# A change to a kernel

A Trainium2 kernel in raw Bass. Each change is traced through the code before it is run; then its result is given, and at the end why.

## The inputs

From the reference program:

~~~python
kernel_name = 'mk_recurrent_d1_jaxref_r8_6585af'
_drawn_inputs = setup_inputs
def setup_inputs(seed: int=0):
    np.random.seed(seed)
    _w = jnp.asarray
    def _L0_attn_setup():
        import jax, jax.numpy as jnp
        import numpy as np
        B, N, D_MODEL, H, D_HEAD = (1, 256, 128, 16, 64)
        A0, A1, LIM = (1.0, 1.0, 1.0)
        def _fastmax_causal_p1(q, k, v):
            qn = jnp.max(jnp.linalg.norm(q, axis=-1), axis=-1)[..., None, None]
            kn = jnp.max(jnp.linalg.norm(k, axis=-1), axis=-1)[..., None, None]
            q = LIM * q / qn
            k = LIM * k / kn
            n = q.shape[2]
            kv = jnp.cumsum(k[..., :, None] * v[..., None, :], axis=2)
            num = A0 * jnp.cumsum(v, axis=2) + A1 * jnp.einsum('bhnd,bhnde->bhne', q, kv)
            ksum = jnp.cumsum(k, axis=2)
            den = A0 * jnp.arange(1, n + 1, dtype=q.dtype) + A1 * jnp.einsum('bhnd,bhnd->bhn', q, ksum)
            return num / den[..., None]
        key = jax.random.key(seed)
        ks = jax.random.split(key, 6)
        s = 1.0 / np.sqrt(D_MODEL).astype(np.float32)
        return {'X': jax.random.normal(ks[0], (B, N, D_MODEL), jnp.float32), 'Wq': jax.random.normal(ks[1], (H * D_HEAD, D_MODEL), jnp.float32) * s, 'Wk': jax.random.normal(ks[2], (H * D_HEAD, D_MODEL), jnp.float32) * s, 'Wv': jax.random.normal(ks[3], (H * D_HEAD, D_MODEL), jnp.float32) * s, 'Wo': jax.random.normal(ks[4], (D_MODEL, H * D_HEAD), jnp.float32) * s, 'bo': jnp.zeros((D_MODEL,), jnp.float32)}
    _L0_attn_in = _L0_attn_setup()
    def _L0_ffn_setup():
        import jax, jax.numpy as jnp
        import numpy as np
        DIM = 128
        HIDDEN = 384
        SCALE = 1.0 / 127.0
        def _dequant(w_int, dtype):
            return w_int.astype(dtype) * jnp.asarray(SCALE, dtype)
        key = jax.random.key(seed)
        k_x, k_g, k_u, k_d = jax.random.split(key, 4)
        x = jax.random.normal(k_x, (4, 256, DIM), dtype=jnp.float32)
        w_gate = jax.random.randint(k_g, (HIDDEN, DIM), -127, 128, dtype=jnp.int32)
        w_up = jax.random.randint(k_u, (HIDDEN, DIM), -127, 128, dtype=jnp.int32)
        w_down = jax.random.randint(k_d, (DIM, HIDDEN), -127, 128, dtype=jnp.int32)
        return {'x': x, 'w_gate': w_gate, 'w_up': w_up, 'w_down': w_down}
    _L0_ffn_in = _L0_ffn_setup()
    _d = {'L0_attn_X': _L0_attn_in['X'], 'L0_attn_Wq': _L0_attn_in['Wq'], 'L0_attn_Wk': _L0_attn_in['Wk'], 'L0_attn_Wv': _L0_attn_in['Wv'], 'L0_attn_Wo': _L0_attn_in['Wo'], 'L0_attn_bo': _L0_attn_in['bo'], 'L0_ffn_w_gate': _L0_ffn_in['w_gate'], 'L0_ffn_w_up': _L0_ffn_in['w_up'], 'L0_ffn_w_down': _L0_ffn_in['w_down']}
    _x0 = _d['L0_attn_X']
    _d['L0_attn_X'] = jax.random.normal(jax.random.fold_in(jax.random.key(seed), 1), (16, 512, 128), dtype=_x0.dtype)
    del _x0
    return _d
def setup_inputs(seed=0):
    import zlib
    import numpy as np
    out = dict(_drawn_inputs(seed))
    spreads = {'L0_attn_bo': (0.0, 0.1)}
    factors = {}
    for name, (base, spread) in spreads.items():
        noise = np.random.default_rng([zlib.crc32(name.encode()), seed]).standard_normal(out[name].shape)
        drawn = base * np.exp(spread * noise) if base else spread * noise
        out[name] = jnp.asarray(drawn.astype(out[name].dtype))
    for name, factor in factors.items():
        out[name] = (out[name] * factor).astype(out[name].dtype)
    return out
~~~

## The kernel

This version passes the check below. Parts that the changes do not touch are left out, as marked.

~~~python
from contextlib import ExitStack
import concourse.bass as bass
from concourse import mybir
ALU = mybir.AluOpType
ACT = mybir.ActivationFunctionType
AX = mybir.AxisListType
F32 = mybir.dt.float32
F32R = mybir.dt.float32r
F16 = mybir.dt.float16
BF16 = mybir.dt.bfloat16
I32 = mybir.dt.int32
P = 128
DH = 64
# ... lines 14 to 29 stand in the diff
    FF = WgT.shape[1]
    C = N // P
    NP = HD // P
    NF = FF // P
    NH = 2 * NP
    HH = HD // 2
    assert D == P and N == C * P and C == 4 and NP == 8 and NF == 3
    x_dram = X.rearrange("b (c p) d -> b p c d", p=P)
    out_dram = out.rearrange("b (c p) d -> b p c d", p=P)
    with ExitStack() as ctx:
        def sb(name, shape, dt=F32):
            return ctx.enter_context(nc.sbuf_tensor(name, shape, dt))
        def pb(name):
            return ctx.enter_context(nc.psum_tensor(name, [P, 512], F32))
        def sem(name):
            return ctx.enter_context(nc.semaphore(name))
        wq = sb("wq", [P, HD])
        wk = sb("wk", [P, HD])
# ... lines 48 to 50 left out
        wg_i = sb("wg_i", [P, FF], I32)
        wu_i = sb("wu_i", [P, FF], I32)
        wd_i = sb("wd_i", [P, NF, D], I32)
        wg = sb("wg", [P, FF])
        wu = sb("wu", [P, FF])
        wd = sb("wd", [P, NF, D])
        wv_s = sb("wv_s", [P, HD])
        wo_s = sb("wo_s", [P, NP, D])
        wq_p = [sb(f"wq_{x}", [P, HD], F16) for x in ("hi", "lo")]
        wk_p = [sb(f"wk_{x}", [P, HD], F16) for x in ("hi", "lo")]
        wv_p = [sb(f"wv_{x}", [P, HD], F16) for x in ("hi", "lo")]
        wo_p = [sb(f"wo_{x}", [P, NP, D], F16) for x in ("hi", "lo")]
        wg_p = [sb(f"wg_{x}", [P, FF], F16) for x in ("hi", "lo")]
        wu_p = [sb(f"wu_{x}", [P, FF], F16) for x in ("hi", "lo")]
        wd_p = [sb(f"wd_{x}", [P, NF, D], F32R) for x in ("hi", "lo")]
        wq_sq = sb("wq_sq", [P, HD], BF16)
        wk_sq = sb("wk_sq", [P, HD], BF16)
        qk_total = sb("qk_total", [P, 2])
        qk_exp = sb("qk_exp", [P, 2], I32)
        qk_biased = sb("qk_biased", [P, 2], I32)
# ... lines 71 to 76 stand in the diff
        exp_biased = sb("exp_biased", [P, NP], I32)
        exp_half = sb("exp_half", [P, NP], I32)
        exp_down = sb("exp_down", [P, NP], I32)
        scale_down = sb("scale_down", [P, NP], I32)
        scale_up = sb("scale_up", [P, NP], I32)
        down_diag = sb("down_diag", [P, NP, P], F32R)
        wo_sq = sb("wo_sq", [P, NP, D], BF16)
        wo_t = sb("wo_t", [P, NP, D])
        col_sq = sb("col_sq", [P, D])
        col_exp = sb("col_exp", [P, D], I32)
        col_biased = sb("col_biased", [P, D], I32)
        col_half = sb("col_half", [P, D], I32)
        col_exp_down = sb("col_exp_down", [P, D], I32)
        col_down = sb("col_down", [P, D], I32)
        col_diag = sb("col_diag", [P, D])
        out_down = sb("out_down", [P, 1])
        out_up = sb("out_up", [P, 1], I32)
# ... lines 94 to 99 stand in the diff
        chunk_pick = sb("chunk_pick", [P, 3, P], F16)
        chunk_count = sb("chunk_count", [P, 1])
        lo_rows = sb("lo_rows", [P, 1])
        causal = sb("causal", [P, P])
        head_sum = sb("head_sum", [P, 32])
        norm_pick = sb("norm_pick", [P, 4])
        head_rows = sb("head_rows", [P, P])
        minus_half = sb("minus_half", [P, C])
# ... lines 108 to 137 left out
        q_hi = sb("q_hi", [P, 3, N], F16)
        q_lo = sb("q_lo", [P, 3, N], F16)
        k_hi = sb("k_hi", [P, 2, N], F16)
        k_lo = sb("k_lo", [P, 2, N], F16)
# ... lines 142 to 145 left out
        state_lo = sb("state_lo", [P, 3, VE], F16)
        weights = sb("weights", [P, 2, C, P])
        w_hi = sb("w_hi", [P, 2, C, P], F16)
# ... lines 149 to 155 stand in the diff
        o_lo = sb("o_lo", [P, 2, C, 2, DH], F16)
        oT_hi = sb("oT_hi", [P, 2, C, P], F16)
        oT_lo = sb("oT_lo", [P, 2, C, P], F16)
        b_s_both = ctx.enter_context(nc.psum_tensor("b_s", [P, 2, 512], F32))
# ... lines 160 to 164 left out
        b_y = pb("b_y")
        def o_bank(h):
            return b_s_both[:, h, 0:C * VE].rearrange("p (c e) -> p c e", c=C)
        def q_bank(n):
            return b_s_both[:, 0] if n == 1 else b_q[:, :]
        def k_bank(n):
            return b_s_both[:, 1] if n == 1 else b_k[:, :]
        first_banks = (b_x[:, :], b_y[:, :], b_x[:, :], b_y[:, :])
# ... lines 173 to 179 left out
        ffn_in = sem("ffn_in")
# ... lines 181 to 186 left out
        qk_sq_ready = sem("qk_sq_ready")
        qk_sq_ps = sem("qk_sq_ps")
# ... lines 189 to 194 stand in the diff
        down_ps = sem("down_ps")
        wv_scaled = sem("wv_scaled")
        wo_scaled = sem("wo_scaled")
        wo_sq_ready = sem("wo_sq_ready")
        col_sq_ps = sem("col_sq_ps")
        col_step = sem("col_step")
        wo_t_ready = sem("wo_t_ready")
        out_scale_ready = sem("out_scale_ready")
        ffn_scaled = sem("ffn_scaled")
        wq_hi_ready = sem("wq_hi_ready")
        wq_lo_ready = sem("wq_lo_ready")
        wk_hi_ready = sem("wk_hi_ready")
        wk_lo_ready = sem("wk_lo_ready")
        wv_hi_ready = sem("wv_hi_ready")
        wv_lo_ready = sem("wv_lo_ready")
        ffn_hi_ready = sem("ffn_hi_ready")
# ... lines 211 to 214 left out
        pool_const = sem("pool_const")
        zero_fill = sem("zero_fill")
        rows_filled = sem("rows_filled")
        rows_ready = sem("rows_ready")
        v_filled = sem("v_filled")
# ... lines 220 to 242 left out
        norms_ps = sem("norms_ps")
        norm_max_ready = sem("norm_max_ready")
# ... lines 245 to 250 stand in the diff
        k_hi_ready = sem("k_hi_ready")
        k_lo_ready = sem("k_lo_ready")
# ... lines 253 to 285 left out
        halves = [slice(i * HH, (i + 1) * HH) for i in range(2)]
        TURNS = 2 * 16
        PAIRS = NB * NP
        def some(count):
            return count > 0
# ... lines 291 to 368 left out
        def _(pool):
            pool.memset(minus_half[:, :], -0.5).then_inc(fill_ready, 1)
            pool.memset(ones_b[:, :], 1.0).then_inc(fill_ready, 1)
            pool.memset(ident[:, :], 0.0).then_inc(zero_fill, 1)
            pool.memset(causal[:, :], 1.0).then_inc(zero_fill, 1)
            pool.memset(head_sum[:, :], 0.0).then_inc(zero_fill, 1)
# ... lines 375 to 381 stand in the diff
                               pattern=[[1, P]], channel_multiplier=-1).then_inc(pool_const, 1)
            def ln_rstd_of(b):
# ... lines 384 to 393 stand in the diff
                if some(2 * u):
                    pool.wait_ge(o_ps, 2 * u)
                pool.tensor_tensor(w_lo[:, h], weights[:, h], w_hi[:, h], ALU.subtract).then_inc(w_lo_ready[h], 1)
            def outputs_lo(u):
# ... lines 398 to 400 left out
                pool.tensor_tensor(o_lo[:, u % 2], o[:, u % 2], o_hi[:, u % 2], ALU.subtract)\
                    .then_inc(o_lo_ready, 1)
            def hidden_lo(b, f):
                pool.wait_ge(hid_hi_ready, b * NF + f + 1)
                pool.tensor_tensor(hid_lo[:, f, :], hidden[:, (b * NF + f) % 2], hid_hi[:, f, :].bitcast(F32),
                                   ALU.subtract).then_inc(hid_lo_ready, 1)
            def rows_lo(b):
# ... lines 408 to 411 left out
                pool.tensor_tensor(xs_lo[:, :, :], xn[:, :, :], xs_hi[:, :, :], ALU.subtract).then_inc(xs_lo_ready, 1)
            def scale_gate(b):
# ... lines 414 to 417 left out
                pool.tensor_tensor(gate_up[:, :], gate[:, :], out_up[:, :].bitcast(F32).to_broadcast([P, N]), ALU.mult)\
                    .then_inc(gate_up_ready, 1)
            pool.wait_ge(fill_ready, 2)
            ln_rstd_of(0)
# ... lines 422 to 431 stand in the diff
                    pool.affine_select(out=cols, in_=cols, compare_op=ALU.not_equal, fill=1.0, base=-h,
                                       pattern=[[0, DH]], channel_multiplier=1).then_inc(pool_const, 1)
            pool.wait_ge(pool_const, 16)
            groups = before_chunk[:, :, :].rearrange("p c (g r) -> p c g r", g=4)
            for c in range(3):
                pool.memset(groups[:, c, :, c:3], 1.0).then_inc(pool_const, 1)
            pool.memset(ones_r[:, :].bitcast(F32), 1.0).then_inc(pool_const, 1)
            pool.memset(v_hi[:, :, :, :, DH:VE], 1.0).then_inc(v_filled, 1)
            pool.memset(v_lo[:, :, :, :, DH:VE], 0.0).then_inc(v_filled, 1)
# ... lines 441 to 461 left out
            for par in range(2):
                pool.tensor_copy(vs[:, par, :, DH:DH + 1],
                                 chunk_count[:, :].rearrange("p (h o) -> p h o", o=1).to_broadcast([P, NH, 1]))\
                    .then_inc(rows_ready, 1)
# ... lines 466 to 477 stand in the diff
            pool.tensor_tensor(wo_s[:, :, :], wo[:, :, :],
                               scale_up[:, :].bitcast(F32).rearrange("p (t o) -> p t o", o=1).to_broadcast([P, NP, D]),
                               ALU.mult).then_inc(wo_scaled, 1)
# ... lines 481 to 491 stand in the diff
                        outputs_lo(u - 1)
                    split_weights(u, 0)
                    if u + 2 < PAIRS:
                        invert_norms(u + 2)
                        split_weights(u, 1)
                    if t == 0 and not first:
# ... lines 498 to 502 left out
                    if first and t == 1:
                        pool.wait_ge(wo_hi_ready, 1)
                        pool.tensor_tensor(wo_p[1][:, :, :], wo_t[:, :, :], wo_p[0][:, :, :],
                                           ALU.subtract).then_inc(wo_lo_ready, 1)
# ... lines 507 to 510 left out
        def _(pe):
            def split_product(out_ps, stationary, moving, start=True, stop=True):
                (s_hi, s_lo), (m_hi, m_lo) = stationary, moving
                pe.matmul(out_ps, s_hi, m_hi, start=start, stop=False, skip_group_check=True)
                pe.matmul(out_ps, s_hi, m_lo, start=False, stop=False, skip_group_check=True)
                return pe.matmul(out_ps, s_lo, m_hi, start=False, stop=stop, skip_group_check=True)
            def tile(parts, t):
# ... lines 518 to 526 stand in the diff
                pe.wait_ge(wv_hi_ready, half)
                pe.wait_ge(wv_lo_ready, half)
            def ffn_weights(count):
                pe.wait_ge(ffn_hi_ready, count)
# ... lines 531 to 541 stand in the diff
            def values(b, half, c, bank):
                split_product(bank, tile((x_hi[b % 2], x_lo[b % 2]), c), [w[:, halves[half]] for w in wv_p])\
                    .then_inc(v_ps, 1)
            def norms(n):
                pe.wait_ge(q_sq_ready, n + 1)
                pe.wait_ge(k_sq_ready, n + 1)
                if some(n):
                    pe.wait_ge(norm_sq_ready, n)
                for g in range(4):
                    sq = (q_sq, k_sq)[g // 2]
                    mm = pe.matmul(norms_ps_view[32 * g:32 * g + 32], head_sum[:, :],
                                   sq[:, (g % 2) * (N // 2):(g % 2 + 1) * (N // 2)], start=True, stop=True)
                mm.then_inc(norms_ps, 1)
# ... lines 555 to 558 left out
            def states(u, half, pair, v_count):
                pe.wait_ge(k_tok_in[u % 2], TURNS * (u // 2 + 1))
                pe.wait_ge(v_lo_ready, v_count)
                for j in range(3):
                    for p, (k_part, v_part) in enumerate(((0, v_hi), (0, v_lo), (1, v_hi))):
                        for h in range(2):
                            moving = v_part[:, half, j, 2 * pair + h, :].rearrange("p (o e) -> p o e", o=1)
                            mm = pe.matmul(st_ps[h * DH:(h + 1) * DH, j:3],
# ... lines 567 to 569 left out
                                           skip_group_check=True)
                mm.then_inc(state_ps, 1)
            def scores(u):
# ... lines 573 to 576 left out
                for c in range(C):
                    cols = slice(c * P, (c + 1) * P)
                    for p, (k_part, q_part) in enumerate(((k_hi, q_hi), (k_hi, q_lo), (k_lo, q_hi))):
                        for h in range(2):
                            rows = slice(h * DH, (h + 1) * DH)
                            mm = pe.matmul(b_s_both[:, h, cols], k_part[rows, u % 2, cols], q_part[rows, u % 3, cols],
# ... lines 583 to 602 left out
            def attend_own(u, h, half, pair):
                pe.wait_ge(w_lo_ready[h], u + 1)
                for c in range(C):
                    for p, (w_part, v_part) in enumerate(((w_hi, v_hi), (w_hi, v_lo), (w_lo, v_hi))):
                        mm = pe.matmul(o_bank(h)[:, c], w_part[:, h, c], v_part[:, half, c, 2 * pair + h, :],
# ... lines 608 to 626 left out
            def ffn_down(b):
                for f in range(NF):
                    pe.wait_ge(hid_hi_ready, b * NF + f + 1)
                    pe.wait_ge(hid_lo_ready, b * NF + f + 1)
                    mm = split_product(b_n[:, :], [w[:, f, :] for w in wd_p], (hid_hi[:, f, :], hid_lo[:, f, :]),
                                       start=(f == 0), stop=(f == NF - 1))
                mm.then_inc(ffn_ps, 1)
            def turn_xn():
                pe.wait_ge(xn_ready, 1)
                for c in range(C):
                    mm = pe.transpose(b_x[:, c * P:(c + 1) * P], xn[:, c, :], ident[:, :])
                mm.then_inc(xnT_ps, 1)
            def sum_xn(b):
                pe.wait_ge(xs_hi_ready, b + 1)
                pe.wait_ge(xs_lo_ready, b + 1)
                for i, part in enumerate((xs_hi, xs_lo)):
                    for c in range(3):
                        mm = pe.matmul(b_t[:, 0:P], part[:, c, :], before_chunk[:, c, :],
                                       start=(i == 0 and c == 0), stop=(i == 1 and c == 2), skip_group_check=True)
                mm.then_inc(xc_ps, 1)
# ... lines 647 to 651 left out
            def turn_mixed(b):
                pe.wait_ge(mixed_ready, b + 1)
                for c in range(C):
                    mm = pe.transpose(b_t[:, c * P:(c + 1) * P], mixed[:, c * P:(c + 1) * P], ident[:, :])
# ... lines 656 to 664 left out
            for t in range(NP):
                mm = pe.matmul(b_y[:, t:t + 1], wv_sq[:, t * P:(t + 1) * P], ones_b[:, 0:1], start=True, stop=True,
                               skip_group_check=True)
            mm.then_inc(row_sq_ps, 1)
            pe.wait_ge(pool_const, 1)
            turn_xn()
            for i, w_sq in enumerate((wq_sq, wk_sq)):
                pe.wait_ge(qk_sq_ready, i + 1)
                for half in range(2):
# ... lines 674 to 696 stand in the diff
                pe.wait_ge(v_lo_ready, c - 1)
                values(0, 0, c, first_banks[c])
            sum_values(0, 0)
            pe.wait_ge(rows_ready, 3)
            def scale_of_columns():
                pe.wait_ge(wo_sq_ready, 1)
                for t in range(NP):
                    mm = pe.matmul(b_y[:, 0:P], ones_b[:, :], wo_sq[:, t, :], start=(t == 0), stop=(t == NP - 1),
                                   skip_group_check=True)
                mm.then_inc(col_sq_ps, 1)
            def body(b, first, last):
                for t in range(NP):
                    u = b * NP + t
                    n = u + 2
# ... lines 711 to 718 stand in the diff
                    scores(u)
                    if t in (1, 3, 5):
# ... lines 721 to 723 left out
                    if t == 0 and not first:
# ... lines 725 to 776 left out
                    attend_own(u, 1, half, pair)
# ... lines 778 to 780 left out
            for c in range(C):
                mm = pe.transpose(b_q[:, c * P:(c + 1) * P], o[:, (PAIRS - 1) % 2, c].rearrange("p h e -> p (h e)"),
                                  ident[:, :])
# ... lines 784 to 789 stand in the diff
                act.wait_ge(q_ps, n + 1)
                if some(n):
                    act.wait_ge(norms_ps, n)
                act.activation(q_sq[:, :], q_bank(n), ACT.Square).then_inc(q_sq_ready, 1)
            def square_k(n):
                act.wait_ge(k_ps, n + 1)
                if some(n):
# ... lines 797 to 811 stand in the diff
                    act.wait_ge(o_ps, o_count)
                act.activation(v_hi[:, half, c, :, 0:DH], bank.rearrange("p (h e) -> p h e", e=DH), ACT.Copy,
                               scale=V_BACK).then_inc(v_hi_ready, 1)
            def copy_weights(u, h):
# ... lines 816 to 818 left out
                act.activation(w_hi[:, h], weights[:, h], ACT.Copy).then_inc(w_hi_ready[h], 1)
            def copy_state(u):
# ... lines 821 to 823 left out
                act.activation(state_hi[:, :, :], st_ps, ACT.Copy).then_inc(state_hi_ready, 1)
# ... lines 825 to 838 left out
            def copy_xc(b):
                act.wait_ge(xc_ps, b + 1)
                if some(2 * b):
                    act.wait_ge(vs_ps, 2 * b)
                act.activation(xc_hi[:, :], b_t[:, 0:P], ACT.Copy, scale=V_BACK).then_inc(xc_hi_ready, 1)
# ... lines 844 to 854 left out
            def hidden_hi(b, f):
                act.wait_ge(hidden_ready, b * NF + f + 1)
                if some(b):
                    act.wait_ge(ffn_ps, b)
                act.activation(hid_hi[:, f, :], hidden[:, (b * NF + f) % 2], ACT.Copy).then_inc(hid_hi_ready, 1)
            qk_col = qk_scale[:, :].bitcast(F32)
            def weights_hi(part, w, i, cols, ready):
                act.activation(part[0][:, cols], w[:, cols], ACT.Copy, scale=qk_col[:, i:i + 1]).then_inc(ready, 1)
            act.wait_ge(fill_ready, 2)
            act.activation(silu_first[:, :], minus_half[:, 0:1], ACT.Silu)
# ... lines 865 to 867 left out
            act.activation(wq_sq[:, :], wq[:, :], ACT.Square).then_inc(qk_sq_ready, 1)
            act.wait_ge(wk_in, 16)
            act.activation(wk_sq[:, :], wk[:, :], ACT.Square).then_inc(qk_sq_ready, 1)
# ... lines 871 to 876 stand in the diff
            weights_hi(wq_p, wq, 0, halves[1], wq_hi_ready)
            weights_hi(wk_p, wk, 1, halves[1], wk_hi_ready)
            act.wait_ge(wv_scaled, 1)
# ... lines 880 to 911 stand in the diff
                    n = u + 2
                    more = n < PAIRS
                    if more:
                        square_q(n)
                        square_k(n)
                    if first and t == 0:
                        act.wait_ge(wo_scaled, 1)
# ... lines 919 to 935 stand in the diff
                    if t == 1 and not last:
                        copy_rows(b + 1)
                    if first and t == 1:
                        act.wait_ge(wo_t_ready, 1)
                        act.activation(wo_p[0][:, :, :], wo_t[:, :, :], ACT.Copy).then_inc(wo_hi_ready, 1)
                    if t == 3 and not last:
# ... lines 942 to 947 stand in the diff
                        act.wait_ge(ffn_ps, b + 1)
                        if some(b):
# ... lines 950 to 957 left out
        def _(dve):
            def ln_statistics(b, chunks=range(C)):
                dve.wait_ge(x_loaded, 16 * (b + 1))
                for c in chunks:
                    dve.bn_stats(ln_stats[:, c, :], x_in[:, c, :]).then_inc(stats_done, 1)
            def ln_moments(b):
                dve.wait_ge(stats_done, (b + 1) * C)
                dve.tensor_tensor(ln_gap[:, :], ln_stats[:, :, 1], ln_stats[:, :, 4], ALU.subtract)\
                    .then_inc(moment_step, 1)
                dve.tensor_tensor(ln_sum[:, :], ln_stats[:, :, 1], ln_stats[:, :, 4], ALU.add)\
                    .then_inc(moment_step, 1)
                dve.tensor_tensor(ln_dev[:, :], ln_stats[:, :, 2], ln_stats[:, :, 5], ALU.add)\
                    .then_inc(moment_step, 1)
                dve.wait_ge(moment_step, 5 * b + 3)
                dve.scalar_tensor_tensor(out=ln_gap2[:, :], in0=ln_gap[:, :], scalar=0.25 / X_SCALE ** 2, in1=ln_gap[:, :],
                                         op0=ALU.mult, op1=ALU.mult).then_inc(moment_step, 1)
                dve.tensor_scalar(ln_dev2[:, :], ln_dev[:, :], 1.0 / D / X_SCALE ** 2, LN_EPS / X_SCALE ** 2, ALU.mult,
                                  ALU.add)\
                    .then_inc(moment_step, 1)
                dve.tensor_scalar(ln_mean[:, :], ln_sum[:, :], 0.5, None, ALU.mult).then_inc(mean_ready, 1)
                dve.wait_ge(moment_step, 5 * b + 5)
                dve.tensor_tensor(ln_var[:, :], ln_dev2[:, :], ln_gap2[:, :], ALU.add).then_inc(var_ready, 1)
# ... lines 980 to 1000 left out
            def split_values(half, c, count, bank):
                dve.wait_ge(v_hi_ready, count)
                dve.scalar_tensor_tensor(out=v_lo[:, half, c, :, 0:DH], in0=bank.rearrange("p (h e) -> p h e", e=DH),
                                         scalar=V_BACK, in1=v_hi[:, half, c, :, 0:DH], op0=ALU.mult,
                                         op1=ALU.subtract).then_inc(v_lo_ready, 1)
# ... lines 1006 to 1018 left out
            def normalise(u):
# ... lines 1020 to 1022 left out
                dve.reciprocal(rden[:, :, :, :], o_banks[:, :, :, DH:DH + 1]).then_inc(rden_ready, 1)
                dve.wait_ge(rden_ready, u + 1)
                dve.tensor_tensor(o[:, u % 2].rearrange("p c h e -> p h c e"), o_banks[:, :, :, 0:DH],
                                  rden[:, :, :, :].to_broadcast([P, 2, C, DH]), ALU.mult).then_inc(o_ready, 1)
            def reduce_norms(n):
                dve.wait_ge(norms_ps, n + 1)
                dve.tensor_reduce(norm_max_ps, norms_ps_view, AX.X, ALU.max).then_inc(norm_max_ready, 1)
                dve.wait_ge(norm_max_ready, n + 1)
                dve.tensor_tensor(norm_cols[:, :], norm_max_ps.to_broadcast([P, 4]), norm_pick[:, :], ALU.mult)\
                    .then_inc(norm_cols_ready, 1)
            def norms_of_heads(n):
# ... lines 1034 to 1046 stand in the diff
                dve.tensor_tensor(state_lo[:, :, :], st_ps, state_hi[:, :, :], ALU.subtract).then_inc(state_lo_ready, 1)
            def mix(b):
                dve.wait_ge(y_part, (b + 1) * NP)
# ... lines 1050 to 1053 left out
                dve.scalar_tensor_tensor(out=mixed[:, :], in0=b_y[:, :], scalar=bo_t[:, :], in1=gate_up[:, :],
                                         op0=ALU.add, op1=ALU.mult).then_inc(mixed_ready, 1)
# ... lines 1056 to 1069 left out
            def weights_lo(part, w, i, cols, hi_ready, lo_ready, count):
                dve.wait_ge(hi_ready, count)
                dve.scalar_tensor_tensor(out=part[1][:, cols], in0=w[:, cols], scalar=qk_col[:, i:i + 1],
                                         in1=part[0][:, cols], op0=ALU.mult, op1=ALU.subtract).then_inc(lo_ready, 1)
            def values_lo(half):
                cols = halves[half]
                dve.wait_ge(wv_hi_ready, half + 1)
                dve.tensor_tensor(wv_p[1][:, cols], wv_s[:, cols], wv_p[0][:, cols], ALU.subtract)\
                    .then_inc(wv_lo_ready, 1)
# ... lines 1079 to 1102 left out
            def make_diag(i):
                dve.tensor_tensor(down_diag[:, 4 * i:4 * i + 4, :],
                                  ident[:, :].rearrange("p (o q) -> p o q", o=1).to_broadcast([P, 4, P]),
                                  down_col[:, 4 * i:4 * i + 4].to_broadcast([P, 4, P]), ALU.mult)\
                    .then_inc(diag_ready, 1)
            make_diag(0)
            for i in range(2):
                dve.wait_ge(qk_sq_ps, i + 1)
                dve.tensor_reduce(qk_total[:, i:i + 1], b_s_both[:, i], AX.X, ALU.add).then_inc(qk_total_ready, 1)
# ... lines 1112 to 1115 left out
            dve.tensor_scalar(qk_biased[:, :], qk_exp[:, :], 127.0, None, ALU.add).then_inc(qk_step, 1)
            dve.wait_ge(qk_step, 2)
            dve.tensor_scalar(qk_half[:, :], qk_biased[:, :], 1, None, ALU.logical_shift_right).then_inc(qk_step, 1)
            dve.wait_ge(qk_step, 3)
            dve.tensor_scalar(qk_exp_down[:, :], qk_half[:, :], -1.0, 254.0 + QK_LOG, ALU.mult, ALU.add)\
                .then_inc(qk_step, 1)
            dve.wait_ge(qk_step, 4)
            dve.tensor_scalar(qk_scale[:, :], qk_exp_down[:, :], 23, None, ALU.logical_shift_left)\
# ... lines 1124 to 1158 stand in the diff
                dve.wait_ge(col_step, 1)
                dve.tensor_scalar(col_exp[:, :], col_sq[:, :].bitcast(I32), 23, None, ALU.logical_shift_right)\
                    .then_inc(col_step, 1)
                dve.wait_ge(col_step, 2)
                dve.tensor_scalar(col_biased[:, :], col_exp[:, :], 127.0, None, ALU.add).then_inc(col_step, 1)
                dve.wait_ge(col_step, 3)
                dve.tensor_scalar(col_half[:, :], col_biased[:, :], 1, None, ALU.logical_shift_right)\
                    .then_inc(col_step, 1)
                dve.wait_ge(col_step, 4)
                dve.tensor_scalar(col_exp_down[:, :], col_half[:, :], -1.0, 254.0 + O_LOG, ALU.mult, ALU.add)\
                    .then_inc(col_step, 1)
                dve.wait_ge(col_step, 5)
# ... lines 1171 to 1183 left out
            def body(b, first, last):
                for t in range(NP):
                    u = b * NP + t
                    n = u + 2
                    more = n < PAIRS
# ... lines 1189 to 1201 left out
                    if more:
                        reduce_norms(n)
                    make_weights(u, 1)
                    split_state(u)
                    if not more:
# ... lines 1207 to 1212 stand in the diff
                        split_values(0, t - 4, NP * b + 5 + t, b_x[:, :])
                    if t in (4, 5) and b + 2 < NB:
# ... lines 1215 to 1222 stand in the diff
                        scale_columns()
                    if first and t == 1:
# ... lines 1225 to 1230 left out
            dve.tensor_tensor(oT_lo[:, (PAIRS - 1) % 2], b_q[:, :].rearrange("p (c q) -> p c q", c=C),
                              oT_hi[:, (PAIRS - 1) % 2], ALU.subtract).then_inc(oT_lo_last, 1)
# ... lines 1233 to 1257 left out
~~~

## The check

Each version is built for the chip and then run in the instruction-level simulator with its race detector on. The run must end, and the outputs must be finite and agree with the reference within bounds. A version can fail by a data race, a semaphore race, a deadlock, NaN or inf, wrong values, a read of memory that it has not written, or a refusal by the build. The simulator fills memory that was never written with NaN and refuses most reads of bytes that still belong to an earlier tile. The race detector takes semaphore waits and drains, with what follows from them, as order. Queue order serves between TensorE's matmuls and transposes, except in the row-tile case below; on another engine it does not order a compute instruction's write after an earlier compute instruction's read, whatever the distance. It also counts as data races, when nothing orders them, two engines on one PSUM bank and 32-partition quadrant, reads included; two matmuls from different row tiles of one tiling mode into one bank and quadrant; and two Pool instructions in which different Q7 cores both read or both write the same 16 partitions, the cores being counted from each operand's start partition. A wait on an engine's compute instruction covers its earlier compute instructions. Most reads of SBUF or PSUM bytes last written under another tensor's name are refused, padding included.

## Change 1, to the kernel above

~~~diff
--- before.py
+++ after.py
@@ -14,16 +14,16 @@
 VE = DH + 2
 LN_EPS = 1e-5
 DEQUANT = 1.0 / 127.0
-X_SCALE = 64.0
+X_LOG = 6
+X_SCALE = 2.0 ** X_LOG
 QK_LOG = 14
 V_LOG = 4
 V_BACK = 1.0 / (X_SCALE * 2.0 ** V_LOG)
 FF_SCALE = 2.0 ** -14
 FF_BACK = DEQUANT / (X_SCALE * FF_SCALE)
 O_LOG = 8
-Q_SCALE = 64.0
-K_SCALE = 4.0
-W_SCALE = Q_SCALE * K_SCALE
+Q_LOG = 2
+W_SCALE = 256.0
 def build(nc, X, WqT, WkT, WvT, WoT, bo, WgT, WuT, WdT, out):
     NB, N, D = X.shape
     HD = WqT.shape[1]
@@ -71,6 +71,14 @@
         qk_half = sb("qk_half", [P, 2], I32)
         qk_exp_down = sb("qk_exp_down", [P, 2], I32)
         qk_scale = sb("qk_scale", [P, 2], I32)
+        q_rows = sb("q_rows", [P, NP], BF16)
+        head_sq = sb("head_sq", [P, NP])
+        head_exp = sb("head_exp", [P, NP], I32)
+        head_biased = sb("head_biased", [P, NP], I32)
+        head_half = sb("head_half", [P, NP], I32)
+        head_log = sb("head_log", [P, NP], I32)
+        head_scale = sb("head_scale", [P, NP], I32)
+        head_scale_sq = sb("head_scale_sq", [P, NP])
         wv_sq = sb("wv_sq", [P, HD], BF16)
         row_sq = sb("row_sq", [P, NP])
         exp_sq = sb("exp_sq", [P, NP], I32)
@@ -94,6 +102,7 @@
         bo_t = sb("bo_t", [P, 1])
         ident = sb("ident", [P, P])
         ones_b = sb("ones_b", [P, P], BF16)
+        head_ones = sb("head_ones", [P, P], BF16)
         silu_first = sb("silu_first", [P, 1])
         ones_r = sb("ones_r", [P, P], F32R)
         chunk_rows = sb("chunk_rows", [P, 3, P])
@@ -149,7 +158,8 @@
         w_lo = sb("w_lo", [P, 2, C, P], F16)
         norm_cols = sb("norm_cols", [P, 4])
         norm_sq = sb("norm_sq", [P, 2])
-        norm_inv = sb("norm_inv", [P, 2])
+        norm_prod = sb("norm_prod", [P, 1])
+        norm_inv = sb("norm_inv", [P, 1])
         rden = sb("rden", [P, 2, C, 1])
         o = sb("o", [P, 2, C, 2, DH])
         o_hi = sb("o_hi", [P, 2, C, 2, DH], F16)
@@ -189,6 +199,12 @@
         qk_total_ready = sem("qk_total_ready")
         qk_step = sem("qk_step")
         qk_scale_ready = sem("qk_scale_ready")
+        head_ones_ready = sem("head_ones_ready")
+        q_rows_ps = sem("q_rows_ps")
+        q_rows_ready = sem("q_rows_ready")
+        head_sq_ps = sem("head_sq_ps")
+        head_step = sem("head_step")
+        head_scale_ready = sem("head_scale_ready")
         row_sq_ps = sem("row_sq_ps")
         scale_step = sem("scale_step")
         diag_ready = sem("diag_ready")
@@ -245,6 +261,7 @@
         norm_cols_ready = sem("norm_cols_ready")
         spread_done = sem("spread_done")
         norm_sq_ready = sem("norm_sq_ready")
+        norm_prod_ready = sem("norm_prod_ready")
         norm_inv_ready = sem("norm_inv_ready")
         q_hi_ready = sem("q_hi_ready")
         q_lo_ready = sem("q_lo_ready")
@@ -375,7 +392,8 @@
             pool.memset(norm_pick[:, :], 0.0).then_inc(zero_fill, 1)
             pool.memset(head_rows[:, :], 0.0).then_inc(zero_fill, 1)
             pool.memset(before_chunk[:, :, :], 0.0).then_inc(zero_fill, 1)
-            pool.wait_ge(zero_fill, 6)
+            pool.memset(head_ones[:, :], 0.0).then_inc(zero_fill, 1)
+            pool.wait_ge(zero_fill, 7)
             pool.affine_select(out=ident[:, :], in_=ident[:, :], compare_op=ALU.not_equal, fill=1.0, base=0,
                                pattern=[[-1, P]], channel_multiplier=1).then_inc(pool_const, 1)
             pool.affine_select(out=causal[:, :], in_=causal[:, :], compare_op=ALU.is_ge, fill=0.0, base=0,
@@ -384,10 +402,10 @@
                 pool.wait_ge(var_ready, b + 1)
                 pool.tensor_tensor(ln_rstd[:, :], ln_var[:, :], minus_half[:, :], ALU.pow).then_inc(rstd_ready, 1)
             def invert_norms(n):
-                pool.wait_ge(norm_sq_ready, n + 1)
+                pool.wait_ge(norm_prod_ready, n + 1)
                 if some(n):
                     pool.wait_ge(k_lo_ready, n)
-                pool.tensor_tensor(norm_inv[:, :], norm_sq[:, :], minus_half[:, 0:2], ALU.pow)\
+                pool.tensor_tensor(norm_inv[:, :], norm_prod[:, :], minus_half[:, 0:1], ALU.pow)\
                     .then_inc(norm_inv_ready, 1)
             def split_weights(u, h):
                 pool.wait_ge(w_hi_ready[h], u + 1)
@@ -422,10 +440,13 @@
             for h in range(2):
                 pool.wait_ge(pool_const, 2 + h)
                 pool.memset(head_sum[h * DH:(h + 1) * DH, h:h + 1], 1.0).then_inc(pool_const, 1)
+                pool.wait_ge(pool_const, 3 + h)
+                pool.memset(head_ones[h * DH:(h + 1) * DH, h * DH:(h + 1) * DH], 1.0).then_inc(head_ones_ready, 1)
+            pool.wait_ge(head_ones_ready, 2)
             for g in range(4):
                 quadrant = slice(32 * g, 32 * g + 32)
                 pool.wait_ge(pool_const, 4 + 3 * g)
-                pool.memset(norm_pick[quadrant, g:g + 1], (Q_SCALE if g < 2 else K_SCALE) ** -2)\
+                pool.memset(norm_pick[quadrant, g:g + 1], 1.0 if g < 2 else W_SCALE ** -2)\
                     .then_inc(pool_const, 1)
                 for h in range(2):
                     cols = head_rows[quadrant, h * DH:(h + 1) * DH]
@@ -466,12 +487,13 @@
             for i, (lo, w, hi) in enumerate((
                     (wg_p[1][:, :], wg[:, :], wg_p[0][:, :]), (wu_p[1][:, :], wu[:, :], wu_p[0][:, :]),
                     (wd_p[1][:, :, :], wd[:, :, :], wd_p[0][:, :, :].bitcast(F32)))):
-                if i == 0:
-                    invert_norms(0)
-                if i == 2:
-                    invert_norms(1)
                 pool.wait_ge(ffn_hi_ready, i + 1)
                 pool.tensor_tensor(lo, w, hi, ALU.subtract).then_inc(ffn_lo_ready, 1)
+            invert_norms(0)
+            pool.wait_ge(wv_hi_ready, 2)
+            pool.tensor_tensor(wv_p[1][:, halves[1]], wv_s[:, halves[1]], wv_p[0][:, halves[1]], ALU.subtract)\
+                .then_inc(wv_lo_ready, 1)
+            invert_norms(1)
             ln_rstd_of(1)
             pool.wait_ge(wo_in, 32)
             pool.wait_ge(scale_step, 6)
@@ -481,11 +503,6 @@
             def body(b, first, last):
                 for t in range(NP):
                     u = b * NP + t
-                    if first and t == 1:
-                        pool.wait_ge(col_step, 6)
-                        pool.tensor_tensor(wo_t[:, :, :], wo_s[:, :, :],
-                                           col_down[:, :].bitcast(F32).rearrange("p (o d) -> p o d", o=1)
-                                           .to_broadcast([P, NP, D]), ALU.mult).then_inc(wo_t_ready, 1)
                     if t in (3, 5, 7):
                         hidden_lo(b, (t - 3) // 2)
                     if not (first and t == 0):
@@ -518,9 +535,10 @@
                 return [w[:, t * P:(t + 1) * P] for w in parts]
             def x_of(b):
                 return (x_hi[b % 2][:, :], x_lo[b % 2][:, :])
-            def qk_weights(half):
+            def q_weights(half):
                 pe.wait_ge(wq_hi_ready, half)
                 pe.wait_ge(wq_lo_ready, half)
+            def k_weights(half):
                 pe.wait_ge(wk_hi_ready, half)
                 pe.wait_ge(wk_lo_ready, half)
             def v_weights(half):
@@ -531,11 +549,16 @@
                 pe.wait_ge(ffn_lo_ready, count)
             def project_qk(n):
                 t = n % NP
+                if n in (0, 4):
+                    q_weights(1 if n == 0 else 2)
                 if some(n - 1):
                     pe.wait_ge(q_lo_ready, n if n > 2 else 1)
                 split_product(q_bank(n), tile(wq_p, t), x_of(n // NP)).then_inc(q_ps, 1)
                 if n == 1:
                     norms(0)
+                    pe.wait_ge(wv_scaled, 2)
+                if n in (0, 4):
+                    k_weights(1 if n == 0 else 2)
                 if some(n - 1):
                     pe.wait_ge(k_lo_ready, n if n > 2 else 1)
                 split_product(k_bank(n), tile(wk_p, t), x_of(n // NP)).then_inc(k_ps, 1)
@@ -674,23 +697,32 @@
                     mm = pe.matmul(b_s_both[:, i], ones_b[:, :], w_sq[:, halves[half]], start=(half == 0),
                                    stop=(half == 1))
                 mm.then_inc(qk_sq_ps, 1)
+            for t in range(NP):
+                mm = pe.matmul(b_y[:, NP + t:NP + t + 1], wq_sq[:, t * P:(t + 1) * P], ones_b[:, 0:1], start=True, stop=True,
+                               skip_group_check=True)
+            mm.then_inc(q_rows_ps, 1)
             pe.wait_ge(pool_const, CONSTS)
-            for i in range(2):
+            def spread_scale(i):
                 pe.wait_ge(diag_ready, i + 1)
                 pe.wait_ge(qk_total_ready, i + 1)
                 pe.matmul(b_s_both[:, i], ones_r[:, :], down_diag[:, 4 * i:4 * i + 4, :], start=True, stop=True)\
                     .then_inc(down_ps, 1)
+            spread_scale(0)
             x_turned(0)
-            qk_weights(1)
             project_qk(0)
-            pe.wait_ge(wv_scaled, 2)
+            spread_scale(1)
+            pe.wait_ge(q_rows_ready, 1)
+            pe.wait_ge(head_ones_ready, 2)
+            pe.matmul(b_y[:, 2 * NP:3 * NP], head_ones[:, :], q_rows[:, :], start=True, stop=True,
+                      skip_group_check=True).then_inc(head_sq_ps, 1)
+            pe.wait_ge(wv_scaled, 1)
             project_qk(1)
-            sum_xn(0)
             spread_norms(0)
             v_weights(1)
             values(0, 0, 0, first_banks[0])
             norms(1)
-            pe.wait_ge(scale_step, 1)
+            sum_xn(0)
+            pe.wait_ge(head_step, 1)
             values(0, 0, 1, first_banks[1])
             spread_norms(1)
             for c in range(2, C):
@@ -711,8 +743,6 @@
                     half, pair = t // 4, t % 4
                     more = n < PAIRS
                     if more:
-                        if first and t == 2:
-                            qk_weights(2)
                         project_qk(n)
                     if first and t == 0:
                         pe.wait_ge(v_lo_ready, C)
@@ -784,6 +814,7 @@
             mm.then_inc(oT_ps_last, 1)
             project_out(PAIRS - 1)
             turn_mixed(NB - 1)
+        head_col = head_scale[:, :].bitcast(F32)
         @block.scalar
         def _(act):
             def square_q(n):
@@ -797,15 +828,16 @@
                     act.wait_ge(norms_ps, n)
                 act.activation(k_sq[:, :], k_bank(n), ACT.Square).then_inc(k_sq_ready, 1)
             def scale_q(n):
-                act.wait_ge(norm_inv_ready, n + 1)
+                act.wait_ge(head_scale_ready, 1)
                 if some(n - 2):
                     act.wait_ge(o_ps, 2 * (n - 2))
-                act.activation(q_hi[:, n % 3], q_bank(n), ACT.Copy, scale=norm_inv[:, 0:1]).then_inc(q_hi_ready, 1)
+                act.activation(q_hi[:, n % 3], q_bank(n), ACT.Copy, scale=head_col[:, n % NP:n % NP + 1]).then_inc(q_hi_ready, 1)
             def scale_k(n):
+                act.wait_ge(norm_inv_ready, n + 1)
                 if some(n - 1):
                     act.wait_ge(scores_ps, 2 * (n - 1))
                     act.wait_ge(k_tok_in[n % 2], TURNS * (n // 2))
-                act.activation(k_hi[:, n % 2], k_bank(n), ACT.Copy, scale=norm_inv[:, 1:2]).then_inc(k_hi_ready, 1)
+                act.activation(k_hi[:, n % 2], k_bank(n), ACT.Copy, scale=norm_inv[:, 0:1]).then_inc(k_hi_ready, 1)
             def copy_values(half, c, count, o_count, bank):
                 act.wait_ge(v_ps, count)
                 if some(o_count):
@@ -871,6 +903,10 @@
             act.wait_ge(xnT_ps, 1)
             act.activation(x_hi[0][:, :], b_x[:, :], ACT.Copy).then_inc(x_hi_ready, 1)
             copy_rows(0)
+            act.wait_ge(ffn_in, 48)
+            for dst, src, scale in ((wg[:, :], wg_i[:, :], FF_SCALE), (wu[:, :], wu_i[:, :], FF_SCALE),
+                                    (wd[:, :, :], wd_i[:, :, :], DEQUANT)):
+                act.activation(dst, src, ACT.Copy, scale=scale).then_inc(ffn_scaled, 1)
             act.wait_ge(qk_scale_ready, 1)
             weights_hi(wq_p, wq, 0, halves[0], wq_hi_ready)
             weights_hi(wk_p, wk, 1, halves[0], wk_hi_ready)
@@ -880,32 +916,27 @@
             act.activation(wv_p[0][:, halves[0]], wv_s[:, halves[0]], ACT.Copy).then_inc(wv_hi_ready, 1)
             square_q(0)
             square_k(0)
-            act.wait_ge(ffn_in, 48)
-            for dst, src, scale in ((wg[:, :], wg_i[:, :], FF_SCALE), (wu[:, :], wu_i[:, :], FF_SCALE),
-                                    (wd[:, :, :], wd_i[:, :, :], DEQUANT)):
-                act.activation(dst, src, ACT.Copy, scale=scale).then_inc(ffn_scaled, 1)
-            def ffn_hi(i, part, w):
+            for i, (part, w) in enumerate(((wg_p[0][:, :], wg[:, :]), (wu_p[0][:, :], wu[:, :]))):
                 act.wait_ge(ffn_scaled, i + 1)
                 act.activation(part, w, ACT.Copy).then_inc(ffn_hi_ready, 1)
-            ffn_hi(0, wg_p[0][:, :], wg[:, :])
             square_q(1)
-            ffn_hi(1, wu_p[0][:, :], wu[:, :])
+            scale_q(0)
             square_k(1)
-            copy_xc(0)
-            ffn_hi(2, wd_p[0][:, :, :], wd[:, :, :])
-            scale_q(0)
+            act.wait_ge(ffn_scaled, 3)
+            act.activation(wd_p[0][:, :, :], wd[:, :, :], ACT.Copy).then_inc(ffn_hi_ready, 1)
+            act.wait_ge(wv_scaled, 2)
+            act.activation(wv_p[0][:, halves[1]], wv_s[:, halves[1]], ACT.Copy).then_inc(wv_hi_ready, 1)
             scale_k(0)
             act.wait_ge(v_filled, 2)
             copy_values(0, 0, 1, 0, first_banks[0])
+            scale_q(1)
+            copy_xc(0)
             copy_values(0, 1, 2, 0, first_banks[1])
-            scale_q(1)
             scale_k(1)
             copy_values(0, 2, 3, 0, first_banks[2])
             copy_values(0, 3, 4, 0, first_banks[3])
             act.wait_ge(rows_ready, 3)
             copy_sums(0, 0)
-            act.wait_ge(wv_scaled, 2)
-            act.activation(wv_p[0][:, halves[1]], wv_s[:, halves[1]], ACT.Copy).then_inc(wv_hi_ready, 1)
             def body(b, first, last):
                 for t in range(NP):
                     u = b * NP + t
@@ -919,17 +950,16 @@
                         act.activation(wo_sq[:, :, :], wo_s[:, :, :], ACT.Square).then_inc(wo_sq_ready, 1)
                     if not (first and t == 0):
                         copy_outputs(u - 1)
-                    if t in (2, 4, 6):
-                        hidden_hi(b, t // 2 - 1)
                     copy_weights(u, 0)
                     copy_state(u)
+                    if more:
+                        scale_q(n)
                     if t < 4:
                         copy_values(1, t, NP * b + 5 + t, 16 * b, b_x[:, :])
                     elif not last:
                         copy_values(0, t - 4, NP * b + 5 + t, 16 * b + 8, b_x[:, :])
                     copy_weights(u, 1)
                     if more:
-                        scale_q(n)
                         scale_k(n)
                     if first and t == 0:
                         copy_sums(0, 1)
@@ -942,6 +972,8 @@
                         copy_xc(b + 1)
                     if t in (4, 6) and not last:
                         copy_sums(b + 1, t // 2 - 2)
+                    if t in (2, 4, 6):
+                        hidden_hi(b, t // 2 - 1)
                     if t in (0, 2, 4):
                         silu_hidden(b, t // 2)
                     if t == 7:
@@ -1034,13 +1066,19 @@
                 dve.wait_ge(spread_done, n + 1)
                 dve.tensor_reduce(norm_sq[:, :], spread_ps.rearrange("p (j s) -> p j s", s=2), AX.X, ALU.max)\
                     .then_inc(norm_sq_ready, 1)
+                dve.wait_ge(norm_sq_ready, n + 1)
+                if some(n):
+                    dve.wait_ge(norm_inv_ready, n)
+                dve.scalar_tensor_tensor(out=norm_prod[:, :], in0=norm_sq[:, 0:1],
+                                         scalar=head_scale_sq[:, n % NP:n % NP + 1], in1=norm_sq[:, 1:2],
+                                         op0=ALU.mult, op1=ALU.mult).then_inc(norm_prod_ready, 1)
             def split_q(n):
                 dve.wait_ge(q_hi_ready, n + 1)
-                dve.scalar_tensor_tensor(out=q_lo[:, n % 3], in0=q_bank(n), scalar=norm_inv[:, 0:1], in1=q_hi[:, n % 3],
+                dve.scalar_tensor_tensor(out=q_lo[:, n % 3], in0=q_bank(n), scalar=head_col[:, n % NP:n % NP + 1], in1=q_hi[:, n % 3],
                                          op0=ALU.mult, op1=ALU.subtract).then_inc(q_lo_ready, 1)
             def split_k(n):
                 dve.wait_ge(k_hi_ready, n + 1)
-                dve.scalar_tensor_tensor(out=k_lo[:, n % 2], in0=k_bank(n), scalar=norm_inv[:, 1:2], in1=k_hi[:, n % 2],
+                dve.scalar_tensor_tensor(out=k_lo[:, n % 2], in0=k_bank(n), scalar=norm_inv[:, 0:1], in1=k_hi[:, n % 2],
                                          op0=ALU.mult, op1=ALU.subtract).then_inc(k_lo_ready, 1)
             def split_state(u):
                 dve.wait_ge(state_hi_ready, u + 1)
@@ -1124,35 +1162,56 @@
                 .then_inc(qk_scale_ready, 1)
             dve.wait_ge(x_hi_ready, 1)
             dve.tensor_tensor(x_lo[0][:, :], b_x[:, :], x_hi[0][:, :], ALU.subtract).then_inc(x_lo_ready, 1)
-            make_diag(1)
             weights_lo(wq_p, wq, 0, halves[0], wq_hi_ready, wq_lo_ready, 1)
             weights_lo(wk_p, wk, 1, halves[0], wk_hi_ready, wk_lo_ready, 1)
-            for i in range(2):
+            make_diag(1)
+            dve.wait_ge(q_rows_ps, 1)
+            dve.tensor_copy(q_rows[:, :], b_y[:, NP:2 * NP]).then_inc(q_rows_ready, 1)
+            def scale_values(i):
                 dve.wait_ge(down_ps, i + 1)
                 dve.tensor_tensor(wv_s[:, halves[i]], wv[:, halves[i]], b_s_both[:, i], ALU.mult).then_inc(wv_scaled, 1)
+            scale_values(0)
             dve.wait_ge(xs_hi_ready, 1)
             dve.tensor_tensor(xs_lo[:, :, :], xn[:, :, :], xs_hi[:, :, :], ALU.subtract).then_inc(xs_lo_ready, 1)
             values_lo(0)
-            weights_lo(wq_p, wq, 0, halves[1], wq_hi_ready, wq_lo_ready, 2)
-            weights_lo(wk_p, wk, 1, halves[1], wk_hi_ready, wk_lo_ready, 2)
+            scale_values(1)
+            dve.wait_ge(head_sq_ps, 1)
+            dve.tensor_copy(head_sq[:, :], b_y[:, 2 * NP:3 * NP]).then_inc(head_step, 1)
+            dve.wait_ge(head_step, 1)
+            dve.tensor_scalar(head_exp[:, :], head_sq[:, :].bitcast(I32), 23, None, ALU.logical_shift_right)\
+                .then_inc(head_step, 1)
+            dve.wait_ge(head_step, 2)
+            dve.tensor_scalar(head_biased[:, :], head_exp[:, :], 127.0, None, ALU.add).then_inc(head_step, 1)
+            dve.wait_ge(head_step, 3)
+            dve.tensor_scalar(head_half[:, :], head_biased[:, :], 1, None, ALU.logical_shift_right)\
+                .then_inc(head_step, 1)
+            dve.wait_ge(head_step, 4)
+            dve.scalar_tensor_tensor(out=head_log[:, :], in0=qk_half[:, 0:1].to_broadcast([P, NP]),
+                                     scalar=127.0 + Q_LOG - QK_LOG - X_LOG, in1=head_half[:, :],
+                                     op0=ALU.add, op1=ALU.subtract).then_inc(head_step, 1)
+            dve.wait_ge(head_step, 5)
+            dve.tensor_scalar(head_scale[:, :], head_log[:, :], 23, None, ALU.logical_shift_left)\
+                .then_inc(head_scale_ready, 1)
+            dve.wait_ge(head_scale_ready, 1)
+            dve.tensor_tensor(head_scale_sq[:, :], head_col, head_col, ALU.mult).then_inc(head_step, 1)
+            dve.wait_ge(head_step, 6)
+            ln_statistics(1)
             reduce_norms(0)
+            split_q(0)
+            norms_of_heads(0)
+            ln_moments(1)
+            reduce_norms(1)
+            split_q(1)
+            norms_of_heads(1)
+            split_k(0)
+            dve.wait_ge(v_filled, 2)
+            split_values(0, 0, 1, first_banks[0])
             split_xc(0)
-            norms_of_heads(0)
-            dve.wait_ge(v_filled, 2)
-            ln_statistics(1)
-            reduce_norms(1)
-            ln_moments(1)
-            split_q(0)
-            split_k(0)
-            norms_of_heads(1)
-            split_values(0, 0, 1, first_banks[0])
             split_values(0, 1, 2, first_banks[1])
-            split_q(1)
             split_k(1)
             split_values(0, 2, 3, first_banks[2])
             split_values(0, 3, 4, first_banks[3])
             split_sums(0, 0)
-            values_lo(1)
             def scale_columns():
                 dve.wait_ge(col_sq_ps, 1)
                 dve.tensor_copy(col_sq[:, :], b_y[:, 0:P]).then_inc(col_step, 1)
@@ -1207,6 +1266,7 @@
                         split_last_weights(u)
                     if more:
                         norms_of_heads(n)
+                        split_q(n)
                     if t < 4:
                         split_values(1, t, NP * b + 5 + t, b_x[:, :])
                     elif not last:
@@ -1215,8 +1275,15 @@
                         ln_statistics(b + 2, range(2 * t - 8, 2 * t - 6))
                     if t == 6 and b + 2 < NB:
                         ln_moments(b + 2)
+                    if first and t == 0:
+                        weights_lo(wq_p, wq, 0, halves[1], wq_hi_ready, wq_lo_ready, 2)
+                        weights_lo(wk_p, wk, 1, halves[1], wk_hi_ready, wk_lo_ready, 2)
+                    if first and t == 1:
+                        dve.wait_ge(wo_scaled, 1)
+                        dve.tensor_tensor(wo_t[:, :, :], wo_s[:, :, :],
+                                          col_down[:, :].bitcast(F32).rearrange("p (o d) -> p o d", o=1)
+                                          .to_broadcast([P, NP, D]), ALU.mult).then_inc(wo_t_ready, 1)
                     if more:
-                        split_q(n)
                         split_k(n)
                     if first and t == 0:
                         split_sums(0, 1)
~~~

### Trace

1. Hunks in order.
   - Constants: `Q_SCALE` and `K_SCALE` go, `X_LOG=6` and `Q_LOG=2` come, `W_SCALE` stays 256.
   - New SBUF: `q_rows`, the `head_*` tiles, `head_ones`, `norm_prod`; `norm_inv` becomes [P,1]. Six head semaphores and `norm_prod_ready` are new.
   - Pool: `head_ones` fill and blocks; `norm_pick` values; `invert_norms` reads `norm_prod`; `wv_p[1]` half 1 moves here from DVE; `wo_t` leaves.
   - PE: weight waits move into `project_qk`; q_rows products go to `b_y[:, 8:16]`, head_sq to `b_y[:, 16:24]`; `spread_scale` is split; `sum_xn(0)` moves; `scale_step` 1 becomes `head_step` 1.
   - ACT: `scale_q` uses `head_col`; ffn scaling, `scale_q`, `hidden_hi` and the wv half 1 copy move.
   - DVE: `norm_prod`, the head chain, a reordered prologue, `wo_t`, and later weights_lo for half 1.

2. Pool constants. `zero_fill` now has 7 increments and the wait is 7. `pool_const` is 2 after the two selects. For h=0 the `head_sum` memset makes 3 and the wait is 3; for h=1 it makes 4 and the wait is 4. The head_ones blocks write partitions 0-63 and 64-127. Does a different Q7 core write 64-127 unordered? The wait before the h=1 `head_sum` covers earlier full-width instructions, the next wait covers `head_sum`, and `head_ones_ready` 2 precedes the quadrants. `head_ones` increments its own semaphore, so the counts 4+3g and 16 stay.

3. Arithmetic. With weight total 2^e, `qk_half` is 127+e/2, so raw q in PSUM carries 2^(6+14-e/2). `head_log` is 127+2-14-6 + (127+e/2) - (127+eh/2) = 109+e/2-eh/2, a factor 2^(-18+e/2-eh/2). The product is 2^(2-eh/2), that is 4 over the head's weight norm. k is scaled by (q2·hs²·k2/65536)^-0.5, so q_hi·k_hi carries 256, equal to `W_SCALE`. Typical q_hi is near 0.5 and k_hi near 6; state sums over 384 tokens stay far below the fp16 limit. `norm_prod` is about 2^24. Values hold.

4. Head sums. The `wq_sq` tile as stationary against ones gives one value per q feature. Block-diagonal `head_ones` sums within each head, so both 64-row halves get their own power of two. Every head tile has a writer before its read, with waits `head_step` 1 to 5, `head_scale_ready` 1 and `head_step` 6. PSUM is read by `tensor_copy` on DVE, which is legal.

5. Two engines increment `wv_lo_ready`. Can PE's wait for 1 be met by Pool's increment? Pool waits `wv_hi_ready` 2; ACT's second copy waits `wv_scaled` 2; `scale_values(1)` follows `values_lo(0)` on DVE, and a wait covers earlier instructions. Pool's increment is therefore always the second.

6. `b_s_both`. `spread_scale(i)` waits `qk_total_ready` i+1. `project_qk(1)` writes bank 0 after `wv_scaled` 1 and bank 1 after `wv_scaled` 2. Both DVE reads are finished first.

7. Prologue cycle hunt.
   - PE: `project_qk(0)` needs weights_lo, which DVE does before `make_diag(1)`. `spread_scale(1)` then gets `diag_ready` 2. `norms(0)` needs both squares of n=0; ACT reaches them after `wv_scaled` 1, from `down_ps` 1.
   - DVE: `scale_values(1)` needs `down_ps` 2, already issued. `split_q(0)` needs ACT's `scale_q(0)`, after `square_q(1)`, which needs q_ps 2 and norms_ps 1.
   - Pool: `invert_norms(0)` follows `ffn_hi_ready` 3, which ACT gives before `scale_k(0)`.
   - `split_q(1)` needs `scale_q(1)`, behind `copy_values(0, 0, 1, ...)`, for which PE needs `v_weights(1)`. `norms_of_heads(1)` needs spread 2, behind `head_step` 1, which is past, and norm_inv 1. `invert_norms(1)` needs `k_lo_ready` 1, from `split_k(0)`. No cycle.

8. Norm buffers. Does `norm_sq` for n+1 overwrite an unread value? `norm_prod(n)` precedes `norm_cols(n+1)` on DVE; PE waits on that before `spread_norms(n+1)`, and DVE waits `spread_done`. The `norm_prod` tile is guarded by `norm_inv_ready` n. `norm_inv` readers are `scale_k` and `split_k`, covered by `k_lo_ready` n.

9. Body. At u=0, n=2 uses tile 2 of half 0; half 1 is first used at n=4 (u=2), with waits for 2, and DVE writes it at t=0. `scale_q(n)` waits `o_ps` 2u and now precedes `copy_values`, while DVE's `split_q(n)` precedes `split_values`: the same order on both. At u=127 `more` is false. `hidden_hi` at t=2, 4, 6 still precedes Pool's `hidden_lo` at 3, 5, 7. `wo_t` waits `wo_scaled`; ACT waits `wo_t_ready`, and Pool follows through `wo_hi_ready`. On DVE `wo_t` follows `reduce_norms` at t=1, whose wait for `norm_max_ready` covers the `col_step` 6 instruction of t=0.

10. `b_y`. The head_sq matmul waits `q_rows_ready`; `values(0, 0, 1)` waits `head_step` 1, after the head_sq copy. The first write, `b_y[:, NP + t:NP + t + 1]`, has no direct wait after DVE's copy of row_sq out of columns 0:8. The Trainium skill's PSUM page says disjoint columns of one bank and quadrant still collide. Is that copy ordered earlier? PE passes `xn_ready` 1 and `qk_sq_ready` 2. If DVE copies row_sq before finishing xn, `xn_ready` orders it; otherwise nothing printed does. The DVE lines that decide this are left out.

11. `sum_xn(0)` now follows `norms(1)` and writes `b_t`. ACT's `copy_xc(0)` and DVE's `split_xc(0)` follow by semaphores, and printed prologue work on `b_x`, `b_y` and `b_s` is apart from it.

12. Weighing. Counts, scaling and the prologue waits close. The riskiest new access is the q_rows product into `b_y` beside row_sq's read; `xn_ready` would close it if the copy stands before xn. No printed line shows a fault, so a pass is the likelier forecast, with a bank conflict as the main alternative.

Verdict before the run: it passes the check (chance of passing: 66 in 100).

### Result

The version failed with a data race.

~~~text
PsumBankConflict: PSUM bank conflict (core 0): PE WRITE(b_y) and the earlier DVE READ(b_y) both use PSUM bank 7, partitions 0-31, and nothing orders them: the earlier instruction is DVE instruction #16 and engine PE is only synchronized with DVE instructions through #15.
Prior Instruction I-25250 : DVE TensorCopy wait:S[row_sq_ps]>=1 out=[dt.float32@row_sq_set:[[8, 128], [1, 8]]] in=[dt.float32@b_y_set:[[512, 128], [1, 8]]]  update:S[scale_step]++1
Current Instruction I-3542 :  PE Matmult out=[dt.float32@b_y_set+8:[[512, 128], [1, 1]]] in=[dt.bfloat16@ones_b_set:[[128, 128], [1, 1]], dt.bfloat16@wq_sq_set:[[1024, 128], [1, 128]]] start_tensor_calc=True stop_tensor_calc=True tile_size=(128, 128) tile_position=(0, 0) 
~~~

## Trying a fix

Step 10's open case holds: DVE `TensorCopy` #16 reads columns 0-7 of `b_y`, the added q_rows `Matmult` writes column 8 of bank 7, and PE knows DVE only through #15. A wait for #16's `scale_step` increment must precede the added loop.

~~~diff
--- before.py
+++ after.py
@@ -698,4 +698,5 @@
                                    stop=(half == 1))
                 mm.then_inc(qk_sq_ps, 1)
+            pe.wait_ge(scale_step, 1)
             for t in range(NP):
                 mm = pe.matmul(b_y[:, NP + t:NP + t + 1], wq_sq[:, t * P:(t + 1) * P], ones_b[:, 0:1], start=True, stop=True,
~~~

The wait orders every q_rows product after the row_sq copy, and later `b_y` writes follow through `q_rows_ready` and `head_step`. It changes no count. The copy waits only `row_sq_ps` 1, which PE has already given, and PE's later `diag_ready` 1 likely rests on the same copy, so a cycle is unlikely. A fault hidden behind this one, such as the moved `wo_t` or `sum_xn(0)`, remains the main risk. Chance of passing: 73 in 100.

The patched version passed the check.

The run confirms the repair: ordered behind the copy's own `scale_step` increment, the q_rows write no longer conflicts, and no second fault appears in the check; the patched version was not run on a chip. The patch cures the fault. PE gives up only running ahead into the q_rows loop before the copy ends. That the copy gives the first increment of `scale_step` stands in left-out lines, and the pass bears it out; that `diag_ready` rests on this copy remains a guess at such lines.

## Why change 1 failed

The rule is PSUM bank × quadrant, from the check and the Trainium skill's PSUM page, so disjoint columns do not help. Before the change, the next printed `b_y` write, `values(0, 0, 1, first_banks[1])`, stood behind `pe.wait_ge(scale_step, 1)`; the change turned that wait into `head_step` 1 and put a write ahead. By that page a collision on a chip raises an error and can give the reader wrong data.

The trace in hindsight. Step 10 reached the exact pair: "The first write ... has no direct wait after DVE's copy of row_sq out of columns 0:8." It named the bank rule and saw that only `xn_ready` could give an order. Step 12 then forecast a pass because "No printed line shows a fault", treating an order that no line supplied as probable.

The position of the copy relative to `xn` on DVE is not printed, so certainty was not available. The message settles it: the copy is DVE instruction #16 and PE's waits reach only #15, so `xn_ready`, which PE passes before the loop, does not cover the copy. Step 12's claim that the prologue waits close is therefore false for `b_y`. Step 1 recorded that `scale_step` 1 became `head_step` 1. Step 10 checked `head_step` 1 only for the later `values` write and never set the removed wait against the new first writer.

The recounted scale in step 3, 127+2-14-6 = 109, stands.

To carry over. When a change adds a TensorE write to a PSUM bank ahead of the old next writer, the wait that guarded the old writer must be found and the new write checked for an order after the earlier reader in the same quadrant, for example by a wait on the reader's own increment or on that of a later compute instruction of its engine, even at disjoint columns. An order that rests on an unrelated semaphore stays open until the reader is shown to precede that increment.
